# A change to a kernel

A Trainium2 kernel in raw Bass. Each change is traced through the code before it is run; then its result is given, and at the end why.

## The inputs

From the reference program:

~~~python
kernel_name = 'mk_vit_tower_d1_tok_img256_r4_5d82d7'
~~~

The reference program's inputs, by name, type and shape:

~~~text
x: float32 [64, 64, 64, 3]
L0_tok_fc0_w: float32 [3, 32]
L0_tok_fc0_b: float32 [32]
L0_tok_sw0: float32 [32, 32, 20, 20]
L0_tok_cw0: float32 [32, 32]
L0_tok_cb0: float32 [32]
L0_tok_sw1: float32 [32, 32, 20, 20]
L0_tok_cw1: float32 [32, 32]
L0_tok_cb1: float32 [32]
L0_tok_sw2: float32 [32, 32, 20, 20]
L0_tok_cw2: float32 [32, 32]
L0_tok_cb2: float32 [32]
L0_tok_sw3: float32 [32, 32, 20, 20]
L0_tok_cw3: float32 [32, 32]
L0_tok_cb3: float32 [32]
L0_tok_fc1_w: float32 [32, 64]
L0_tok_fc1_b: float32 [64]
L0_tok_fc2_w: float32 [64, 1]
L0_tok_fc2_b: float32 [1]
L0_attn_W_Q: float32 [64, 64]
L0_attn_W_K: float32 [64, 64]
L0_attn_W_V: float32 [64, 64]
L0_ffn_gate_w: float32 [64, 64]
L0_ffn_lattice_weights: float32 [64, 64, 64]
L0_ffn_out_w: float32 [64, 64]
L0_ffn_out_b: float32 [64]
L0_ffn_ln_g: float32 [64]
L0_ffn_ln_b: float32 [64]
~~~

## The kernel

This version passes the check below. Parts that the changes do not touch are left out, as marked.

~~~python
from collections import Counter
from contextlib import ExitStack
import math
import numpy as np
import concourse.bass as bass
from concourse import mybir
F32 = mybir.dt.float32
F32R = mybir.dt.float32r
ALU = mybir.AluOpType
ACT = mybir.ActivationFunctionType
AX_X = mybir.AxisListType.X
IMAGES, HH, WW = 64, 64, 64
CH = 32
MODES = 20
LAYERS = 4
PAIRS = IMAGES // 2
QUARTERS = 4
RING = 4
IN_RING = 2
PAD_N = 96
MIXES = MODES // 2
MIX_STEPS = MIXES
RING_W = 3
GROUP = 16
HID = 64
IN_CH = 4
LIFT_E = 32 // IN_CH
SLOT = 1024
SLOTS = 4
TOKENS = IMAGES * HH
TILES = TOKENS // 128
D = 64
EXPERTS = 64
TOP_K = 6
EPS = 1e-5
CHUNKS = 4
# ... lines 37 to 40 left out
def dft_constants():
# ... lines 42 to 45 left out
    cos, sin = np.cos(angle), np.sin(angle)
    twice = np.where(k == 0, 1.0, 2.0)
    fwd_w = np.zeros((4, 32, 2, 2, 32))
    for wh in range(2):
        w = slice(32 * wh, 32 * wh + 32)
        fwd_w[:, :, wh, 0, :MODES] = norm * twice * cos[w]
        fwd_w[:, :, wh, 1, :MODES] = -norm * twice * sin[w]
    fwd_h = np.zeros((2, 2, 2, 32, 2, 2, 32))
    inv_h = np.zeros((2, 2, 2, 32, 2, 2, 32))
    for parity in range(2):
        for ph in range(2):
            for n in range(32):
                outer, inner, r, s = 2 * ph + n // 16, n // 4 % 4, n // 2 % 2, n % 2
                a, b = (outer, inner) if parity == 0 else (inner, outer)
                h = 32 * s + 8 * a + 2 * b + r
                for kh in range(MODES):
                    at = kh // 2 * 2
                    fwd_h[parity, :, 0, n, ph, kh % 2, at] = cos[h, kh]
                    fwd_h[parity, :, 0, n, ph, kh % 2, at + 1] = -sin[h, kh]
                    fwd_h[parity, :, 1, n, ph, kh % 2, at] = sin[h, kh]
                    fwd_h[parity, :, 1, n, ph, kh % 2, at + 1] = cos[h, kh]
        for p in range(4):
            for n in range(32):
                half, s, q, r = n // 16, n // 8 % 2, n // 2 % 4, n % 2
                if p // 2 != half:
                    continue
                a, b = (p, q) if parity == 0 else (q, p)
                h = 32 * s + 8 * a + 2 * b + r
                for kh in range(MODES):
                    at = kh // 2 * 2
                    inv_h[parity, :, kh % 2, at, p % 2, 0, n] = cos[h, kh]
# ... lines 77 to 95 stand in the diff
def attention_constants():
    f = np.float32
    gamma, scale_base = 0.96875, 512.0
    even = np.arange(0, D, 2, dtype=f)
    inv_freq = (f(1.0) / f(10000.0) ** (even / f(D))).astype(f)
    pos = np.arange(HH, dtype=f)
    ang = pos[:, None] * inv_freq[None, :]
    sin, cos = np.sin(ang), np.cos(ang)
    base = (even + f(0.4 * D)) / f(1.4 * D)
    scale = base[None, :] ** (pos[:, None] / f(scale_base))
    rope = np.zeros((128, 4, D), f)
    for k, sc in enumerate((scale, 1.0 / scale)):
        for image in range(2):
            rows = slice(image * HH, image * HH + HH)
            rope[rows, 2 * k, 0::2] = cos * sc
            rope[rows, 2 * k, 1::2] = cos * sc
            rope[rows, 2 * k + 1, 0::2] = -sin * sc
            rope[rows, 2 * k + 1, 1::2] = sin * sc
    decay = np.zeros((128, 128), f)
    for image in range(2):
        for m in range(HH):
            n = np.arange(m, HH)
            decay[image * HH + m, image * HH + n] = gamma ** (n - m)
    select = np.zeros((4, 2, EXPERTS // 4, EB // 4, 2, D), f)
    for e in range(EXPERTS // 4):
        select[:, :, e, e // 2, e % 2, :] = 1.0
    return rope.reshape(128, -1), decay, select.reshape(128, -1)
def flat(t):
    names = " ".join("abcd"[:len(t.shape) - 1])
    return t.rearrange(f"p {names} -> p ({names})") if len(t.shape) > 2 else t
def across(t, n):
    return t.rearrange("p (a k) -> p a k", a=1).broadcast_to([t.shape[0], n, t.shape[1]])
def along(t, n):
    return t.rearrange("p (k a) -> p k a", a=1).broadcast_to([t.shape[0], t.shape[1], n])
class Front:
    def __init__(self, ctx, nc):
        self.modes = ctx.enter_context(nc.sbuf_tensor("modes", [128, IMAGES, MODES // 2, 32], F32))
        self.space, self.at = flat(self.modes[:]), 0
# ... lines 134 to 143 left out
        self.rows = self.part(2, 512)
# ... lines 145 to 149 left out
    def part(self, *shape):
        n = math.prod(shape)
        self.at += n
        names = "abc"[:len(shape)]
        sizes = dict(zip(names, shape))
        del sizes["a"]
        return self.space[:, self.at - n:self.at].rearrange(f"p ({' '.join(names)}) -> p {' '.join(names)}", **sizes)
def store_rows(queue, front, h_dram, g, quarters=range(4)):
    queue.wait_ge(front.rows_set, g + 1)
    dst = h_dram.rearrange("(g i) (s a u r) w -> g a s i u (r w)", i=GROUP, s=2, a=4, u=2)
    for a in quarters:
        for s in range(2):
            queue.dma_start(dst[g, a, s], front.rows[a * 32:(a + 1) * 32, g % 2, s * 256:(s + 1) * 256]).then_inc(
                front.h_stored[g], 16)
def load_tokens(sp, front, h_dram, c):
    src = h_dram.rearrange("(t x) h w -> x h t w", x=2)
    tiles = slice(c * CT, (c + 1) * CT)
    for x in range(2):
        sp.dma_start(front.h[x * HH:(x + 1) * HH, tiles], src[x][:, tiles]).then_inc(front.h_in[c], 16)
def tower(nc, banks, front, ident, ident_in, k_ident, h_dram, wqkv, k_rope, k_decay, x, x_turned, fc0, fc0_t, sw, cwt, cb, fc1_w, fc1_b, fc2_w, fc2_b,
          k_fwd_w, k_fwd_h, k_inv_h, k_inv_w, k_lift_mask):
    act_dram = nc.dram_tensor("act_scratch", (PAIRS, 128, 2 * 4 * 256), F32, kind="Internal").ap()
    with ExitStack() as ctx:
        def sb(name, shape, dt=F32):
            return ctx.enter_context(nc.sbuf_tensor(name, shape, dt))
        def sem(name):
# ... lines 176 to 186 stand in the diff
        conv_b = sb("conv_b", [128, LAYERS])
        w1 = sb("w1", [128, HID])
        b1 = sb("b1", [128, 1])
        w2 = sb("w2", [128, 2])
        w2_at = sb("w2_at", [128, GROUP * 34])
        b2 = sb("b2", [128, 1])
        mode_w = sb("mode_w", [128, RING_W, 2, MODES // 2, 2 * CH])
# ... lines 194 to 196 left out
        turned_h = sb("turned_h", [128, 2, 2, 1024])
        modes = front.modes
        in_modes = flat(act_c[:])[:, 0:2 * QUARTERS * (MODES // 2) * 32].rearrange(
            "p (i k m) -> p i k m", i=2 * QUARTERS, m=32)
        turned_k = sb("turned_k", [128, 2, MODES * CH])
        fc0_span = flat(turned_k[0:CH])[:, 0:LIFT_E * 132]
        fc0_cols = fc0_span[:, 0:LIFT_E * 128].rearrange("c (e n) -> c e n", n=128)
        fc0_places = fc0_span.rearrange("c (e n) -> c e n", n=132)[:, :, 0:128].rearrange(
            "c e (p m) -> c e p m", p=4)[:, :, :, 0:IN_CH]
        inv_out = sb("inv_out", [128, 2, 2, 2, 2, 4, CH, 2])
        unit = [inv_out[:, b].rearrange("p i a s b o r -> p (i a s b o r)").rearrange("p (a n) -> p a n", a=4)
                for b in range(2)]
        unit += [flat(xin[:, 0]).rearrange("p (a n) -> p a n", a=4)]
# ... lines 210 to 229 left out
        act_turned = sem("act_turned")
        w_done = sem("w_done")
        w_turned = sem("w_turned")
        h_done = sem("h_done")
        modes_set = sem("modes_set")
        lifted = sem("lifted")
# ... lines 236 to 250 left out
        lift_consts = [(mask[:, :], k_lift_mask), (fc0_rows[:, :], fc0)]
        rest = [(flat(inv_h[:]), k_inv_h), (inv_w[:, :], k_inv_w)]
        rest += [(conv_b[p * CH:(p + 1) * CH], cb) for p in range(4)]
        rest += [(w1[p * CH:(p + 1) * CH], fc1_w) for p in range(4)]
# ... lines 255 to 259 left out
        block = ctx.enter_context(nc.Block())
        def forward(f, t):
            return QUARTERS + (f - 1) * PAIRS + t
        def after_turn(f, t):
            return (f - 1) * PAIRS + t + 1
        def after_w_turned(n, ph):
            return 2 * n + ph + 1
# ... lines 267 to 275 left out
            return 16 * ((l - 1) * (PAIRS // IN_RING) + t // IN_RING + 1)
        def after_set(l, t):
            return l * PAIRS + t + 1
        def after_store(l, t):
            return 16 * (l * (PAIRS // RING) + t // RING + 1)
# ... lines 281 to 286 stand in the diff
            shared = slice(0, 1) if n % 2 else slice(3, 4)
            own = slice(1, 4) if n % 2 else slice(0, 3)
            return shared, own
        @block.sync
        def _(sp):
            def load_mode_w(l, pair):
                n = l * (MIXES // 2) + pair
                if n >= RING_W:
                    sp.wait_ge(mixed, 2 * (n - RING_W) + 2)
                sp.dma_start(flat(mode_w[:, n % RING_W]), sw[l, pair]).then_inc(mode_w_in[n % RING_W], 16)
            def load_act(l, t):
# ... lines 298 to 301 left out
                else:
                    sp.wait_ge(summed, after_out(0, PAIRS - 1 - LIFT_E * (1 - t), 0))
                sp.wait_ge(act_stored[t % RING], after_store(l - 1, t))
                sp.dma_start(flat(xin[:, t % IN_RING]), act_dram[t]).then_inc(act_in[t % IN_RING], 16)
            def load_head(t):
                if t >= RING:
                    sp.wait_ge(fc1_done, 2 * (t - RING) + 2)
                    sp.wait_ge(act_stored[t % RING], after_store(LAYERS - 1, t))
                else:
                    sp.wait_ge(act_stored[t % RING], after_store(LAYERS - 1, t + PAIRS - RING))
                sp.dma_start(flat(act_c[:, t % RING]), act_dram[t]).then_inc(head_in[t % RING], 16)
            sp.dma_start(flat(turned_w[:, 0, 0]), x_turned[0, :, 0:1024]).then_inc(first_half_in, 16)
            sp.dma_start(flat(fwd_w[:]), k_fwd_w).then_inc(fwd_w_in, 16)
            sp.dma_start(flat(turned_w[:, 0, 1]), x_turned[0, :, 1024:2048]).then_inc(xturned_in[0], 16)
            sp.dma_start(flat(turned_w[:, 1]), x_turned[1]).then_inc(xturned_in[1], 16)
            sp.dma_start(flat(fwd_h[:]), k_fwd_h).then_inc(fwd_h_in, 16)
            for q in range(2, QUARTERS):
                sp.wait_ge(w_done, q - 1)
                sp.dma_start(flat(turned_w[:, q % 2]), x_turned[q]).then_inc(xturned_in[q % 2], 16)
            for dst, src in rest:
                sp.dma_start(dst, src).then_inc(rest_in, 16)
# ... lines 323 to 325 left out
            for q in range(2):
                sp.dma_start(flat(xin[:, q]), x[q]).then_inc(xin_in[q], 16)
            for l in range(LAYERS):
# ... lines 329 to 333 left out
                for t in range(PAIRS):
                    if l == 0 and t % LIFT_E == LIFT_E - 1:
                        sp.wait_ge(summed, after_out(0, t, 1))
                    if l == 0 and t % LIFT_E == LIFT_E - 1 and t // LIFT_E + 2 < QUARTERS:
                        q = t // LIFT_E + 2
                        sp.dma_start(flat(xin[:, q % 2]), x[q]).then_inc(xin_in[q % 2], 16)
# ... lines 340 to 346 left out
            for t in range(RING, PAIRS):
                load_head(t)
                if t == RING:
                    sp.wait_ge(inv_h_done, after_inverse(LAYERS - 1, PAIRS - 1))
                    sp.dma_start(front.w, wqkv).then_inc(front.front_in, 16)
                    sp.dma_start(flat(front.rope), k_rope).then_inc(front.front_in, 16)
# ... lines 353 to 359 left out
        @block.tensor
        def _(pe):
            taken = Counter()
            def take(sem, value):
                pe.wait_ge(sem, value - taken[sem.name])
            def give_back(sem, count):
                pe.nop().then_inc(sem, -count)
            def warm_up(n):
                for _ in range(n):
                    nc.tensor.matmul(banks[:, 1, 384:512], w2_at[:, 0:128], w2_at[:, 0:128], start=True, stop=True)
            def dft_w(n):
                for wh in range(2):
                    if n == 0 and wh == 1:
                        pe.wait_ge(xturned_in[0], 16)
                    for i in range(2):
                        for p in range(4):
                            mm = nc.tensor.matmul(banks[i * 64:(i + 1) * 64, 4 + p, :],
                                                  fwd_w[p * 32:(p + 1) * 32, wh, :],
                                                  turned_w[p * 32:(p + 1) * 32, n % 2, wh, i, :],
                                                  start=(wh == 0), stop=(wh == 1))
                mm.then_inc(w_done, 1)
# ... lines 381 to 394 stand in the diff
                if n >= 2:
                    pe.wait_ge(lift_out, n - 1)
# ... lines 397 to 406 stand in the diff
                    pe.wait_ge(lift_out, PAIRS)
                else:
                    take(modes_set, forward(l, PAIRS - 1) + 1)
                for u in range(MIX_STEPS):
                    n = l * (MIXES // 2) + u // 2
                    if u % 2 == 0:
                        pe.wait_ge(mode_w_in[n % RING_W], 16 * (n // RING_W + 1))
                    if u >= 2:
                        pe.wait_ge(mix_out["act"], after_mix(l, u - 2))
                        pe.wait_ge(mix_out["dve"], after_mix(l, u - 2))
# ... lines 417 to 425 stand in the diff
                    mm.then_inc(mixed, 1)
            def inverse_h(l, t):
                take(modes_turned, after_inverse(l, t))
# ... lines 429 to 441 stand in the diff
                    take(inv_turned, after_inv_turned(l, t, 1))
                    take(act_high, after_set(l, t - 1))
                else:
                    pe.wait_ge(mix_out["dve"], after_mix(l, MIX_STEPS - 1))
                if l == 0:
                    pe.wait_ge(xin_in[t // LIFT_E % 2], 16 * (t // (2 * LIFT_E) + 1))
                else:
                    take(act_in[t % IN_RING], after_load(l, t))
                for q in range(4):
                    for p in range(4):
                        rows_p = slice(p * 32, (p + 1) * 32)
                        w = first_w[rows_p, t % LIFT_E, :] if l == 0 else conv_w[rows_p, l, :]
                        src = xin[rows_p, (t // LIFT_E if l == 0 else t) % IN_RING, :, q, :]
                        nc.tensor.matmul(banks[q * 32:(q + 1) * 32, p, :], w, src, start=True, stop=False,
# ... lines 456 to 462 stand in the diff
                        for s in range(2):
                            for half in range(2):
                                for odd in range(2):
                                    rows, at = slice(odd * 64, (odd + 1) * 64), i * 256 + r * 128 + s * 64
                                    mm = nc.tensor.matmul(
                                        banks[half * 64:(half + 1) * 64, 2 * two + odd, at:at + 64],
                                        inv_out[rows, t % 2, i, two, s, 2 * half:2 * half + 2, :, r].rearrange(
                                            "p b o -> p (b o)"),
                                        inv_w[rows, :], start=False, stop=True, skip_group_check=True)
                mm.then_inc(summed, 1)
            def step(l, j):
                last = l == LAYERS - 1
                if j + 1 < PAIRS:
                    if j >= 3 and not last:
                        take(w_turned, after_w_turned(forward(l + 1, j - 3), 1))
                    else:
                        take(inv_turned, after_inv_turned(l, j, 1))
                    inverse_h(l, j + 1)
                if j >= 4 and not last:
                    take(modes_set, forward(l + 1, j - 4) + 1)
                conv(l, j)
                inverse_w(l, j, 0)
                if j >= 2 and not last:
                    take(act_turned, after_turn(l + 1, j - 2))
                    if j + 1 < PAIRS:
                        take(inv_turned, after_inv_turned(l, j + 1, 1))
                    dft_w(forward(l + 1, j - 2))
                inverse_w(l, j, 1)
                if j >= 3 and not last:
                    take(act_low, after_set(l, j))
                    dft_h(forward(l + 1, j - 3), (l + 1) % 2)
            def steps(l, first, count):
                rounds = count // 2
                used = [(act_high, 2), (inv_turned, 4), (modes_turned, 2), (act_in[0], 16), (act_in[1], 16)]
                if l < LAYERS - 1:
                    used += [(act_low, 2), (act_turned, 2), (w_turned, 4), (modes_set, 2)]
# ... lines 499 to 512 left out
            for e in range(LIFT_E):
                mm = nc.tensor.matmul(banks[:, 3, e * CH:(e + 1) * CH], fc0_cols[:, e, :], conv_w[0:CH, 0, :],
                                      start=True, stop=True)
            mm.then_inc(first_w_filled, 1)
            warm_up(1)
            pe.wait_ge(fwd_h_in, 16)
            for q in range(QUARTERS):
                if q + 1 < QUARTERS:
                    pe.wait_ge(xturned_in[(q + 1) % 2], 16 * ((q + 1) // 2 + 1))
                    take(w_turned, after_w_turned(q, 1))
# ... lines 523 to 533 left out
            for l in range(LAYERS):
                mix(l)
                last = l == LAYERS - 1
# ... lines 537 to 550 left out
                if not last:
                    parity = (l + 1) % 2
# ... lines 553 to 562 left out
                    take(modes_set, ends[0])
                    dft_h(ends[1], parity)
                    take(modes_set, ends[0] + 1)
                    dft_h(ends[2], parity, at=2)
                    keep_busy(2, 4)
            take(act_high, after_set(LAYERS - 1, PAIRS - 1))
            pe.wait_ge(w2_set, 1)
            for n in range(IMAGES + 2):
                if n < IMAGES:
# ... lines 572 to 575 left out
                    for u in range(2):
                        for a in range(4):
                            mm = nc.tensor.matmul(
                                banks[u * HID:(u + 1) * HID, head_bank(n, a), :], w1[a * CH:(a + 1) * CH, :],
                                act_c[a * CH:(a + 1) * CH, n // 2 % RING, n % 2, 2 * u:2 * u + 2, :].rearrange(
                                    "p b m -> p (b m)"), start=True, stop=True)
                    mm.then_inc(fc1_done, 1)
                if n > 1:
# ... lines 584 to 586 left out
                    if i == 0 and done > 0:
                        pe.wait_ge(front.rows_set, done // GROUP)
                    for a in range(4):
                        mm = nc.tensor.matmul(banks[a * 32:(a + 1) * 32, 7, :], w2_at[:, i * 32:i * 32 + 32],
                                              unit[done % 3][:, a, :], start=(i == 0), stop=(i == GROUP - 1),
# ... lines 592 to 600 stand in the diff
            return dst, src
        @block.gpsimd
        def _(pool):
            nc.gpsimd.memset(modes[:, :, :, MODES:32], 0.0).then_inc(pads_zeroed, 1)
        @block.vector
        def _(dve):
            def turn_act(f, t):
                dve.wait_ge(act_ready, after_set(f - 1, t))
                if t >= 2:
                    dve.wait_ge(w_done, forward(f, t - 2) + 1)
                for wh in range(2):
                    src = act_c[:, t % RING].rearrange("p i q m -> p (i q m)").rearrange(
                        "p (n s w) -> p n s w", s=2, w=WW)[:, :, :, wh * 32:(wh + 1) * 32]
                    dst = turned_w[:, t % 2, wh].rearrange("p i (n c s) -> p (i n) s c", c=CH, s=2)
                    last = nc.vector.transpose(dst, src)
                last.then_inc(act_turned, 1)
            def turn_w(n):
                dve.wait_ge(w_done, n + 1)
                for ph in range(2):
                    if n >= 2 and ph == 0:
                        dve.wait_ge(h_done, n - 1)
# ... lines 622 to 643 stand in the diff
            nc.vector.memset(fc0_span, 0.0)
            nc.vector.memset(w2[:], 0.0)
            dve.drain().then_inc(zeroed, 1)
            dve.wait_ge(zeroed, 1)
            dve.wait_ge(first_consts_in, 32)
            nc.vector.tensor_copy(fc0_places, fc0_few[:].rearrange("c (a b k) -> c a b k", a=1, b=1).broadcast_to(
# ... lines 650 to 661 stand in the diff
                for u in range(MIX_STEPS - 1):
                    dve.wait_ge(mixed, after_mix(l, u))
                    nc.vector.tensor_copy(*mix_part(u, 1)).then_inc(mix_out["dve"], 1)
                dve.wait_ge(mixed, after_mix(l, MIX_STEPS - 1))
                nc.vector.tensor_copy(*mix_part(MIX_STEPS - 1, 1, slice(0, 4))).then_inc(few_set["dve"], 1)
# ... lines 667 to 670 left out
                nc.vector.tensor_copy(*mix_part(MIX_STEPS - 1, 1, slice(4, IMAGES))).then_inc(mix_out["dve"], 1)
# ... lines 672 to 676 left out
                for j in range(PAIRS):
                    if j + 1 < PAIRS:
                        turn_inverse(l, j + 1)
                    if not last and j >= 1:
                        turn_act(l + 1, j - 1)
                    if not last and j >= 2:
# ... lines 683 to 700 stand in the diff
                ins.then_inc(chain, 1)
                dve.wait_ge(chain, steps[0])
            squares = flat(turned_k[:])[:, 0:CT * D].rearrange("p (t d) -> p t d", d=D)
            dve.wait_ge(rest_in, REST)
            nc.vector.tensor_copy(w2_at[:].rearrange("p (i k) -> p i k", i=GROUP)[:, :, 0:2],
                                  across(w2[:, :], GROUP)).then_inc(w2_set, 1)
            for g in range(IMAGES // GROUP):
# ... lines 708 to 710 left out
                nc.vector.tensor_scalar(front.rows[:, g % 2, :].rearrange("p (s r w) -> p r s w", s=2, r=4),
                                        banks[:, 7, :].rearrange("p (r s w) -> p r s w", r=4, s=2), b2[:, 0:1], None,
                                        ALU.add).then_inc(front.rows_set, 1)
                if g < IMAGES // GROUP - 1:
                    tiles = slice(g * CT, (g + 1) * CT)
# ... lines 716 to 718 left out
        @block.scalar
        def _(act):
            act.dma_start(fc0_few[:], fc0_t).then_inc(first_consts_in, 16)
            act.dma_start(flat(conv_w[:]), cwt).then_inc(first_consts_in, 16)
            for dst, src in lift_consts:
                act.dma_start(dst, src).then_inc(lift_in, 16)
            act.wait_ge(first_w_filled, 1)
            nc.scalar.copy(flat(first_w[:]), banks[:, 3, 0:LIFT_E * CH]).then_inc(first_w_set, 1)
            for n in range(PAIRS):
                act.wait_ge(lifted, n + 1)
# ... lines 729 to 734 stand in the diff
                for u in range(MIX_STEPS - 1):
                    act.wait_ge(mixed, after_mix(l, u))
                    nc.scalar.copy(*mix_part(u, 0)).then_inc(mix_out["act"], 1)
                act.wait_ge(mixed, after_mix(l, MIX_STEPS - 1))
                nc.scalar.copy(*mix_part(MIX_STEPS - 1, 0, slice(0, 4))).then_inc(few_set["act"], 1)
                nc.scalar.copy(*mix_part(MIX_STEPS - 1, 0, slice(4, IMAGES))).then_inc(mix_out["act"], 1)
                for t in range(PAIRS):
                    if l > 0 or t >= RING:
                        before = (l, t - RING) if t >= RING else (l - 1, t + PAIRS - RING)
                        act.wait_ge(act_stored[t % RING], after_store(*before))
                        if before[0] < LAYERS - 1:
                            act.wait_ge(w_done, forward(before[0] + 1, before[1]) + 1)
                    for two in range(2):
                        at = slice(2 * two, 2 * two + 2)
                        act.wait_ge(summed, after_out(l, t, two))
                        nc.scalar.activation(act_c[:, t % RING, :, at, :].rearrange("p i q m -> p q i m"),
# ... lines 751 to 757 stand in the diff
                    act.wait_ge(fc2_done, n - 2)
                for part in unit_parts(n):
                    at = slice(head_bank(n, part.start), head_bank(n, part.stop))
                    nc.scalar.activation(unit[n % 3][:, part, :], banks[:, at, :], ACT.Gelu,
                                         bias=b1[:, 0:1]).then_inc(unit_set, 1)
def centre(nc, link, src, centred, squares, stats):
    link(nc.vector.tensor_reduce(stats[:, 0, :], src, AX_X, ALU.add))
    link(nc.vector.tensor_scalar(stats[:, 1, :], stats[:, 0, :], -1.0 / D, None, ALU.mult))
    link(nc.vector.tensor_tensor(centred, src, along(stats[:, 1, :], D), ALU.add))
# ... lines 767 to 801 left out
GUARD = 3.0e38
# ... lines 803 to 821 left out
def transformer(nc, slots, ident, front, h_dram, level_dram, gate_t, lattice, out_wt, out_b, ln_g, ln_b, k_select, out):
    with ExitStack() as ctx:
        def sb(name, shape, dt=F32):
            return ctx.enter_context(nc.sbuf_tensor(name, shape, dt))
        def sem(name):
            return ctx.enter_context(nc.semaphore(name))
# ... lines 828 to 887 left out
        spread = [sem(f"ex_spread{half}") for half in range(2)]
# ... lines 889 to 910 left out
        block = ctx.enter_context(nc.Block())
# ... lines 912 to 918 left out
        def _(sp):
            last = CHUNKS - 1
            store_rows(sp, front, h_dram, last, range(2))
            sp.wait_ge(h_stored[last], H_STORES)
# ... lines 923 to 926 left out
            sp.dma_start(flat(lattice_w[:]), lattice).then_inc(lattice_in, 16)
            for half in range(2):
                sp.dma_start(out_w[half * D:(half + 1) * D, :], out_wt).then_inc(weights_in, 16)
# ... lines 930 to 952 left out
        def _(pe):
# ... lines 954 to 961 left out
            def turn(s, rows, tile_of):
                for j in range(CT):
                    mm = nc.tensor.transpose(s[0:rows, j * 128:(j + 1) * 128], tile_of(j), ident[:, :])
                mm.then_inc(filled, 1)
# ... lines 966 to 972 left out
            def project_qkv(c, i, busy=0):
# ... lines 974 to 976 left out
                for j in range(4):
                    at = (4 * i + j) * 128
                    mm = nc.tensor.matmul(s[:, j * 256:j * 256 + 3 * D], normed_t[:, c % 2, at:at + 128],
                                          w[:, :], start=True, stop=True)
                mm.then_inc(filled, 1)
# ... lines 982 to 985 left out
            def score(c, busy=0):
# ... lines 987 to 989 left out
                for j in range(CT):
                    at = slice(j * 128, j * 128 + 128)
                    mm = nc.tensor.matmul(s[:, at], qk_t[:, c % 2, 1, at], qk_t[:, c % 2, 0, at],
                                          start=True, stop=True)
                mm.then_inc(filled, 1)
            def attend(c, busy=0):
                s = slot_of("attend", c, 0, busy)
                wait_moved("scores", c)
                for j in range(CT):
                    mm = nc.tensor.matmul(s[:, j * D:(j + 1) * D], ret_t[:, c % 2, j, :],
                                          qkv[:, c % 2, j, 2 * D:3 * D], start=True, stop=True)
                mm.then_inc(filled, 1)
# ... lines 1002 to 1006 left out
            def gate(c, busy=0):
                s = slot_of("gate", c, 0, busy)
                wait_moved("y_turn", c)
                for j in range(CT):
                    at = (c * CT + j) * 128
                    mm = nc.tensor.matmul(s[:, j * 128:j * 128 + PAD_N], y_t[:, at:at + 128], gate_w[:, :],
                                          start=True, stop=True)
                mm.then_inc(filled, 1)
# ... lines 1015 to 1021 left out
            def spread_half(N, half):
                i, g = DVE_BLOCKS.index(N), N // EB
                if i >= PB:
                    pe.wait_ge(weigh, 2 * (i - PB) + half + 1)
                at, r = g * SLOT + half * 512, PAIR_OF[N] // (EB // 4)
                rows = slice(r * 32, (r + 1) * 32)
                nc.tensor.matmul(slots[:, i % PB, half * 512:(half + 1) * 512],
                                 select[rows, PAIR_OF[N] % (EB // 4), :], halves_t[rows, at:at + 512],
                                 start=True, stop=True).then_inc(spread[half], 1)
            def gather(N):
# ... lines 1032 to 1040 left out
                for j in range(2):
                    mm = nc.tensor.matmul(slots[j * D:(j + 1) * D, SLOTS - 1, g % 2 * 512:g % 2 * 512 + 512],
                                          lattice_w[:, PAIR_OF[N], :], weighted[N % WB][:, j * 512:(j + 1) * 512],
                                          start=(n == 0), stop=(n == EB - 1))
                mm.then_inc(gathered, 1)
            def project(g):
                pe.wait_ge(mixed_out, g + 1)
                for half in range(2):
                    rows = slice(half * D, half * D + D)
                    if half == 1:
                        pe.wait_ge(projected_half, g + 1)
                    for j in range(4):
                        at = g % 2 * 512 + (4 * half + j) * D
                        mm = nc.tensor.matmul(slots[:, SLOTS - 1, at:at + D], mixed[rows, g, j * 128:(j + 1) * 128],
                                              out_w[rows, :], start=True, stop=True)
                    mm.then_inc(projected if half else projected_half, 1)
# ... lines 1057 to 1126 left out
        def _(dve):
# ... lines 1128 to 1141 left out
            def norm_x(c):
                dve.wait_ge(x_root, c + 1)
                invert_root(nc, link, stats_x[:, c])
                nc.vector.tensor_tensor(normed[:, c], centred_x[:, c],
                                        along(stats_x[:, c, 2], D), ALU.mult).then_inc(normed_set, 1)
            def cross(c):
# ... lines 1148 to 1152 left out
                for k in range(2):
# ... lines 1154 to 1157 left out
                    for r in range(2):
                        table = rope[:, 2 * k + 1, :].rearrange("p (i r) -> p i r", r=2)[:, :, r]
                        last = nc.vector.tensor_tensor(swapped[:, :, :, r], pairs[:, :, :, 1 - r],
# ... lines 1161 to 1167 left out
            def decay_scores(c):
                s = slot_of("scores", c)
                nc.vector.tensor_tensor(ret_t[:, c % 2], s.rearrange("p (t n) -> p t n", t=CT),
                                        across(decay[:, :], CT), ALU.mult).then_inc(moved["dve"], 1)
# ... lines 1172 to 1179 left out
            def norm_y(c):
                dve.wait_ge(y_root, c + 1)
                invert_root(nc, link, stats_y[:, c % 2])
                nc.vector.tensor_tensor(y2[:, tiles_of(c), 0, :], centred_y[:, c % 2],
                                        along(stats_y[:, c % 2, 2], D), ALU.mult).then_inc(y_set, 1)
            def rank(c):
                wait_moved("gate", c)
                for t in range(CT):
                    last = nc.vector.max(top[:, t, :], logits[:, c % 2, t, 0:EXPERTS])
# ... lines 1189 to 1193 left out
            def take(c):
                dve.wait_ge(shifted, c + 1)
                link(nc.vector.memset(top[:, :, TOP_K:8], GUARD))
                for t in range(CT):
                    last = nc.vector.match_replace(taken[:, t, :], top[:, t, :], logits[:, c % 2, t, :], -GUARD)
                link(last)
# ... lines 1200 to 1212 left out
            def weigh_half(N, half):
                i, g = DVE_BLOCKS.index(N), N // EB
                dve.wait_ge(spread[half], i + 1)
# ... lines 1216 to 1333 left out
        def _(act):
            def move(stage, c, i, dst, cols=slice(0, SLOT), rows=128):
# ... lines 1336 to 1341 left out
                nc.scalar.copy(dst, s).then_inc(moved["act"], 1)
# ... lines 1343 to 1354 left out
            def double_y(c):
                act.wait_ge(y_set, c + 1)
                nc.scalar.copy(y2[:, tiles_of(c), 1, :], y2[:, tiles_of(c), 0, :]).then_inc(y_copied, 1)
# ... lines 1358 to 1370 left out
            def round_select():
                act.wait_ge(select_in, 16)
                nc.scalar.copy(flat(select[:]), select_raw[:]).then_inc(select_set, 1)
# ... lines 1374 to 1427 left out
            for g in range(CHUNKS):
                act.wait_ge(gathered, (g + 1) * EB)
                nc.scalar.copy(mixed[:, g, :], slots[:, SLOTS - 1, g % 2 * 512:g % 2 * 512 + 512]).then_inc(
                    mixed_out, 1)
                if g < CHUNKS - 1:
                    act.wait_ge(added, g + 1)
                    for t in range(CT):
                        last = nc.scalar.activation(squares[:, 2, t], shifted_y[:, g % 2, t], ACT.Copy,
                                                    accum_out=stats_o[:, 0, t:t + 1])
                    last.then_inc(o_summed, 1)
                    act.wait_ge(o_mean, g + 1)
                    for t in range(CT):
                        last = nc.scalar.activation(centred_o[:, t], shifted_y[:, g % 2, t], ACT.Identity,
                                                    bias=stats_o[:, 1, t:t + 1])
                    last.then_inc(o_centred, 1)
                    act.wait_ge(o_centred, g + 1)
                    for t in range(CT):
                        last = nc.scalar.activation(squares[:, 2, t], centred_o[:, t], ACT.Square,
                                                    accum_out=stats_o[:, 0, t:t + 1])
                    last.then_inc(o_squared, 1)
                act.wait_ge(o_variance, g + 1)
                root(nc, stats_o[:]).then_inc(o_root, 1)
                if g < CHUNKS - 1:
                    act.wait_ge(o_inverse, g + 1)
                    for t in range(CT):
                        last = nc.scalar.activation(centred_o[:, t], centred_o[:, t], ACT.Copy,
                                                    scale=stats_o[:, 2, t:t + 1])
                    last.then_inc(o_scaled, 1)
# ... lines 1456 to 1485 left out
def build(nc, x, x_turned, fc0, fc0_t, sw, cwt, cb, fc1_w, fc1_b, fc2_w, fc2_b, wqkv, gate_t, lattice,
# ... lines 1487 to 1489 left out
    h_dram = nc.dram_tensor("h_scratch", (IMAGES, HH, WW), F32, kind="Internal").ap()
    level_dram = nc.dram_tensor("level_scratch", (EXPERTS, TOKENS), F32, kind="Internal").ap()
    with (
        nc.psum_tensor("slots", [128, SLOTS, SLOT], F32) as slots,
        nc.sbuf_tensor("ident", [128, 128], F32) as ident,
        nc.semaphore("ident_in") as ident_in,
        ExitStack() as ctx,
    ):
        banks = slots[:].rearrange("p s n -> p (s n)").rearrange("p (b n) -> p b n", n=512)
        front = Front(ctx, nc)
        tower(nc, banks, front, ident, ident_in, k_ident, h_dram, wqkv, k_rope, k_decay, x, x_turned, fc0, fc0_t, sw, cwt, cb, fc1_w, fc1_b, fc2_w, fc2_b,
              k_fwd_w, k_fwd_h, k_inv_h, k_inv_w, k_lift_mask)
        transformer(nc, slots, ident, front, h_dram, level_dram, gate_t, lattice, out_wt, out_b, ln_g, ln_b, k_select, out)
def kernel(**inputs):
    import numpy as _np
    import concourse.bacc as _bacc
    from concourse import mybir as _mybir
    from concourse.bass_utils import run_bass_kernel_spmd as _run
# ... lines 1508 to 1521 stand in the diff
    arrays = {
# ... lines 1523 to 1530 stand in the diff
        "fc2_w": f[t + "fc2_w"], "fc2_b": f[t + "fc2_b"],
        "wqkv": _np.concatenate([wq, wk, f["L0_attn_W_V"]], axis=1),
        "gate_t": f["L0_ffn_gate_w"].T,
        "lattice": f["L0_ffn_lattice_weights"].reshape(EXPERTS // 2, 2, D, D).transpose(
            1, 2, 0, 3).reshape(128, -1),
        "out_wt": f["L0_ffn_out_w"].T, "out_b": f["L0_ffn_out_b"],
        "ln_g": f["L0_ffn_ln_g"], "ln_b": f["L0_ffn_ln_b"],
        "k_fwd_w": fwd_w, "k_fwd_h": fwd_h, "k_inv_h": inv_h, "k_inv_w": inv_w, "k_lift_mask": lift_mask(),
        "k_rope": rope, "k_decay": decay, "k_select": select,
        "k_ident": _np.eye(128, dtype=_np.float32),
    }
    nc = _bacc.Bacc("TRN2", target_bir_lowering=False, num_devices=1)
    arrays = {f"in_{n}_dram": _np.ascontiguousarray(a) for n, a in arrays.items()}
    args = [nc.dram_tensor(n, a.shape, _mybir.dt.from_np(a.dtype), kind="ExternalInput").ap()
            for n, a in arrays.items()]
    out = nc.dram_tensor("out_0_dram", (IMAGES, HH, WW), _mybir.dt.float32, kind="ExternalOutput").ap()
# ... lines 1547 to 1549 left out
~~~

## The check

Each version is built for the chip and then run in the instruction-level simulator with its race detector on. The run must end, and the outputs must be finite and agree with the reference within bounds. A version can fail by a data race, a semaphore race, a deadlock, NaN or inf, wrong values, a read of memory that it has not written, or a refusal by the build. The simulator fills memory that was never written with NaN and refuses most reads of bytes that still belong to an earlier tile.

## Change 1, to the kernel above

~~~diff
--- before.py
+++ after.py
@@ -77,19 +77,22 @@
                     inv_h[parity, :, kh % 2, at, p % 2, 1, n] = sin[h, kh]
                     inv_h[parity, :, kh % 2, at + 1, p % 2, 0, n] = -sin[h, kh]
                     inv_h[parity, :, kh % 2, at + 1, p % 2, 1, n] = cos[h, kh]
+    whole_h = np.zeros((4, 32, 2, 2, 128))
+    for b in range(4):
+        whole_h[b] = inv_h.reshape(2, 2, 2, 32, 128)[:, 0].transpose(2, 0, 1, 3)
     kw = np.arange(MODES)
-    place, kwh = kw % MIXES, kw // MIXES
-    places = 16 * (kwh ^ place % 2) + place
+    kwh, b, m = kw // MIXES, kw % MIXES // 2, kw % 2
+    places = 8 * (2 * (kwh ^ b % 2) + m) + b
     inv_w = np.zeros((2, 2, 32, WW))
     inv_w[:, 0, places] = norm * cos.T
     inv_w[:, 1, places] = -norm * sin.T
     f32 = np.float32
     return (fwd_w.reshape(128, -1).astype(f32),
             fwd_h.reshape(2, 128, -1).transpose(1, 0, 2).reshape(128, -1).astype(f32),
-            inv_h.reshape(2, 128, -1).transpose(1, 0, 2).reshape(128, -1).astype(f32),
+            whole_h.reshape(128, -1).astype(f32),
             inv_w.reshape(128, -1).astype(f32))
 def lift_mask():
-    mask = np.zeros((4, LIFT_E, IN_CH, LIFT_E), np.float32)
+    mask = np.zeros((2, LIFT_E, 2 * IN_CH, LIFT_E), np.float32)
     for e in range(LIFT_E):
         mask[:, e, :, e] = 1.0
     return mask.reshape(128, -1)
@@ -176,11 +179,11 @@
             return ctx.enter_context(nc.semaphore(name))
         fwd_w = sb("fwd_w", [128, 2, 64])
         fwd_h = sb("fwd_h", [128, 2, 2, 64])
-        inv_h = sb("inv_h", [128, 2, 128])
+        inv_h = sb("inv_h", [128, 2, 2, 128])
         inv_w = sb("inv_w", [128, WW])
-        lift_w = sb("lift_w", [128, LIFT_E, CH])
+        lift_w = sb("lift_w", [128, LIFT_E, 2 * CH])
         mask = sb("lift_mask", [128, LIFT_E])
-        fc0_rows = sb("fc0_rows", [128, CH])
+        fc0_rows = sb("fc0_rows", [128, 2 * CH])
         fc0_few = sb("fc0_few", [CH, IN_CH])
         first_w = sb("first_w", [128, LIFT_E, CH])
         conv_w = sb("conv_w", [128, LAYERS, CH])
@@ -281,6 +284,11 @@
         def mix_sums(rows, side, half):
             at = 4 - 4 * side + 2 * half
             return banks[rows, at:at + 2, :].rearrange("p b n -> p (b n)")
+        def mix_place(u, side):
+            block, odd = (2 * (u // 4) + side, u // 2 % 2) if u < 8 else (4, side)
+            return 2 * block + odd
+        def modes_from(at):
+            return banks[:, at:at + 2, 0:200].rearrange("p i (k x) -> p i k x", x=MODES)
         def head_bank(n, a):
             return n % 2 * 3 + a
         def unit_parts(n):
@@ -381,14 +389,16 @@
             def dft_h(n, parity, at=0):
                 for ph in range(2):
                     take(w_turned, after_w_turned(n, ph))
-                    for i in range(2):
-                        for kwh in range(2):
-                            mm = nc.tensor.matmul(banks[kwh * 64:(kwh + 1) * 64, at + i, 0:320],
-                                                  fwd_h[i * 64:(i + 1) * 64, parity, ph, :],
-                                                  turned_h[i * 64:(i + 1) * 64, n % 2, ph,
-                                                           kwh * 320:(kwh + 1) * 320].rearrange(
-                                                      "p (b c m) -> p b m c", c=CH, m=2),
-                                                  start=(ph == 0), stop=(ph == 1))
+                    for b in range(MIXES // 2):
+                        for i in range(2):
+                            rows = slice(i * 64, (i + 1) * 64)
+                            for kwh in range(2):
+                                at_kw = kwh * 320 + b * 64
+                                mm = nc.tensor.matmul(
+                                    banks[kwh * 64:(kwh + 1) * 64, at + i, b * 40:(b + 1) * 40],
+                                    turned_h[rows, n % 2, ph, at_kw:at_kw + 64],
+                                    fwd_h[rows, parity, ph, :].rearrange("p (k x) -> p k x", k=2)[:, :, 0:MODES],
+                                    start=(ph == 0), stop=(ph == 1), skip_group_check=True)
                 mm.then_inc(h_done, 1)
             def lift(q, e):
                 n = q * LIFT_E + e
@@ -397,10 +407,10 @@
                 else:
                     pe.wait_ge(lift_w_set, 1)
                     pe.wait_ge(first_w_set, 1)
-                for b in range(4):
-                    rows_b = slice(b * 32, (b + 1) * 32)
-                    mm = nc.tensor.matmul(banks[rows_b, 2 + n % 2, 0:400], lift_w[rows_b, e, :],
-                                          in_modes[rows_b, 2 * q:2 * q + 2, :, 0:MODES], start=True, stop=True)
+                for kwh in range(2):
+                    rows = slice(kwh * 64, (kwh + 1) * 64)
+                    mm = nc.tensor.matmul(banks[rows, 2 + n % 2, 0:400], lift_w[rows, e, :],
+                                          in_modes[rows, 2 * q:2 * q + 2, :, 0:MODES], start=True, stop=True)
                 mm.then_inc(lifted, 1)
             def mix(l):
                 if l == 0:
@@ -417,9 +427,9 @@
                     for m in range(5):
                         for side in range(2):
                             for kwh in range(2):
-                                to = kwh ^ side
+                                k, kh = mix_place(u, side), u % 2 * 5 + m
+                                to = kwh ^ k // 2 % 2
                                 rows, rows_to = slice(kwh * 64, (kwh + 1) * 64), slice(to * 64, (to + 1) * 64)
-                                k, kh = u // 2 * 2 + side, u % 2 * 5 + m
                                 mm = nc.tensor.matmul(mix_sums(rows_to, side, u % 2)[:, m * 128:(m + 1) * 128],
                                                       mode_w[rows, n % RING_W, side, kh, :],
                                                       modes[rows, :, k, 2 * kh:2 * kh + 2], start=True, stop=True)
@@ -429,13 +439,15 @@
                 if t == 0:
                     pe.wait_ge(mix_out["act"], after_mix(l, MIX_STEPS - 1))
                 for i in range(2):
-                    for s in range(2):
-                        for kwh in range(2):
-                            rows = slice(kwh * 64, (kwh + 1) * 64)
-                            mm = nc.tensor.matmul(banks[s * 64:(s + 1) * 64, 4 + 2 * i + kwh, 0:320],
-                                                  inv_h[rows, l % 2, s * 64:(s + 1) * 64],
-                                                  turned_k[rows, t % 2, i * 320:(i + 1) * 320],
-                                                  start=True, stop=True)
+                    for odd in range(2):
+                        at = odd * 320 + i * 160
+                        for s in range(2):
+                            for r in range(4):
+                                rows = slice(r * 32, (r + 1) * 32)
+                                mm = nc.tensor.matmul(banks[s * 64:(s + 1) * 64, 4 + r, i * 256:i * 256 + 160],
+                                                      inv_h[rows, l % 2, odd, s * 64:(s + 1) * 64],
+                                                      turned_k[rows, t % 2, at:at + 160],
+                                                      start=(odd == 0), stop=(odd == 1), skip_group_check=True)
                 mm.then_inc(inv_h_done, 1)
             def conv(l, t):
                 if t > 0:
@@ -456,7 +468,7 @@
                                          skip_group_check=True)
             def keep_busy(n, b):
                 for _ in range(n):
-                    nc.tensor.matmul(banks[:, b, 384:512], inv_h[:, 0, :], inv_h[:, 0, :], start=True, stop=True)
+                    nc.tensor.matmul(banks[:, b, 384:512], inv_h[:, 0, 0, :], inv_h[:, 0, 0, :], start=True, stop=True)
             def inverse_w(l, t, two):
                 for i in range(2):
                     for r in range(2):
@@ -592,9 +604,9 @@
                                               skip_group_check=True)
                     mm.then_inc(fc2_done, 1)
             for _ in range(4):
-                nc.tensor.matmul(banks[:, 0, 0:128], inv_h[:, 0, :], inv_h[:, 0, :], start=True, stop=True)
+                nc.tensor.matmul(banks[:, 0, 0:128], inv_h[:, 0, 0, :], inv_h[:, 0, 0, :], start=True, stop=True)
         def mix_part(u, side, images=slice(0, IMAGES)):
-            k, half = u // 2 * 2 + side, u % 2
+            k, half = mix_place(u, side), u % 2
             dst = modes[:, images, k, half * 10:half * 10 + 10].rearrange("p i (m r) -> p i m r", r=2)
             src = mix_sums(slice(0, 128), side, half)[:, 0:640].rearrange(
                 "p (m i r) -> p i m r", i=IMAGES, r=2)[:, images]
@@ -622,22 +634,21 @@
                     src = flat(banks[:, 4 + 2 * ph:6 + 2 * ph, :]).rearrange("p (n c s) -> p c n s", c=CH, s=2)
                     dst = turned_h[:, n % 2, ph, :].rearrange("p (b c m) -> p c b m", c=CH, m=2)
                     nc.vector.transpose(dst, src).then_inc(w_turned, 1)
-            def turn_h(n, dst, at=0):
-                dve.wait_ge(h_done, n + 1)
-                src = banks[:, at:at + 2, 0:320].rearrange("p i (k c) -> p i k c", c=CH)
-                nc.vector.transpose(dst, src).then_inc(modes_set, 1)
+            def copy_first(q):
+                dve.wait_ge(h_done, q + 1)
+                nc.vector.tensor_copy(in_modes[:, 2 * q:2 * q + 2, :, 0:MODES], modes_from(0)).then_inc(modes_set, 1)
             def turn_modes(l, t):
                 if t >= 2:
                     dve.wait_ge(inv_h_done, after_inverse(l, t - 2))
                 src = modes[:, 2 * t:2 * t + 2].rearrange("p i (b k) m -> p (i b) k m", k=2)
-                dst = turned_k[:, t % 2, :].rearrange("p (n o k) -> p n k o", o=CH, k=2)
+                dst = turned_k[:, t % 2, :].rearrange("p (k n o) -> p n k o", o=CH, k=2)
                 nc.vector.transpose(dst, src).then_inc(modes_turned, 1)
             def turn_inverse(l, t):
                 dve.wait_ge(inv_h_done, after_inverse(l, t))
                 if t >= 2:
                     dve.wait_ge(summed, after_out(l, t - 2, 1))
                 for i in range(2):
-                    src = flat(banks[:, 4 + 2 * i:6 + 2 * i, :]).rearrange("p (n o k) -> p o n k", o=CH, k=2)
+                    src = banks[:, 4:8, i * 256:(i + 1) * 256].rearrange("p r (b o) -> p o r b", o=CH)
                     dst = inv_out[:, t % 2, i].rearrange("p a s b o r -> p o (a s b) r")
                     nc.vector.transpose(dst, src).then_inc(inv_turned, 1)
             nc.vector.memset(w2_at[:], 0.0).then_inc(warm_zeroed, 1)
@@ -650,12 +661,12 @@
                 [CH, LIFT_E, 4, IN_CH])).then_inc(fc0_cols_set, 1)
             turn_w(0)
             dve.wait_ge(lift_in, LIFT)
-            nc.vector.tensor_tensor(lift_w[:], across(fc0_rows[:, :], LIFT_E), along(mask[:, :], CH),
+            nc.vector.tensor_tensor(lift_w[:], across(fc0_rows[:, :], LIFT_E), along(mask[:, :], 2 * CH),
                                     ALU.mult).then_inc(lift_w_set, 1)
             for q in range(QUARTERS):
                 if q + 1 < QUARTERS:
                     turn_w(q + 1)
-                turn_h(q, in_modes[:, 2 * q:2 * q + 2])
+                copy_first(q)
             dve.wait_ge(pads_zeroed, 1)
             for l in range(LAYERS):
                 last = l == LAYERS - 1
@@ -683,18 +694,10 @@
                         turn_w(forward(l + 1, j - 2))
                     if j + 3 < PAIRS:
                         turn_modes(l, j + 3)
-                    if last:
-                        continue
-                    if 3 <= j < PAIRS - 1:
-                        turn_h(forward(l + 1, j - 3), modes[:, 2 * (j - 3):2 * (j - 3) + 2])
                 if not last:
                     turn_act(l + 1, PAIRS - 1)
                     turn_w(forward(l + 1, PAIRS - 2))
-                    for t in range(PAIRS - 4, PAIRS):
-                        if t == PAIRS - 2:
-                            turn_w(forward(l + 1, PAIRS - 1))
-                        turn_h(forward(l + 1, t), modes[:, 2 * t:2 * t + 2],
-                               at=2 if t in (PAIRS - 3, PAIRS - 1) else 0)
+                    turn_w(forward(l + 1, PAIRS - 1))
             steps = [0]
             def link(ins):
                 steps[0] += 1
@@ -729,6 +732,9 @@
                 nc.scalar.copy(modes[:, 2 * n:2 * n + 2, :, 0:MODES],
                                banks[:, 2 + n % 2, 0:400].rearrange(
                                    "p (s k m) -> p s k m", s=2, k=MODES // 2)).then_inc(lift_out, 1)
+            def copy_modes(f, t, at=0):
+                act.wait_ge(h_done, forward(f, t) + 1)
+                nc.scalar.copy(modes[:, 2 * t:2 * t + 2, :, 0:MODES], modes_from(at)).then_inc(modes_set, 1)
             for l in range(LAYERS):
                 if l == 0:
                     act.wait_ge(rest_in, REST)
@@ -751,7 +757,12 @@
                                              banks[:, at, :].rearrange("p q (i m) -> p q i m", i=2), ACT.Gelu,
                                              bias=conv_b[:, l:l + 1]).then_inc(act_high if two else act_low, 1)
                     act.drain().then_inc(act_ready, 1)
+                    if t >= 3 and l < LAYERS - 1:
+                        copy_modes(l + 1, t - 3)
                     act.dma_start(act_dram[t], flat(act_c[:, t % RING])).then_inc(act_stored[t % RING], 16)
+                if l < LAYERS - 1:
+                    for t in range(PAIRS - 3, PAIRS):
+                        copy_modes(l + 1, t, at=0 if t == PAIRS - 2 else 2)
             for n in range(IMAGES):
                 act.wait_ge(fc1_done, n + 1)
                 if n >= 3:
@@ -1508,14 +1519,20 @@
     f = {n: _np.asarray(a) for n, a in inputs.items()}
     t = "L0_tok_"
     half = MODES // 2
-    sw = _np.stack([f[f"{t}sw{n}"] for n in range(LAYERS)]).reshape(LAYERS, CH, CH, half, 2, 2, half)
-    sw = sw.transpose(0, 5, 4, 1, 6, 3, 2)
-    paired = _np.zeros(sw.shape[:6] + (2, CH), _np.float32)
-    for khh in range(2):
-        paired[:, :, khh, :, :, :, khh] = sw[:, :, khh]
+    sw = _np.stack([f[f"{t}sw{n}"] for n in range(LAYERS)]).reshape(LAYERS, CH, CH, half, 2, 2, half // 2, 2)
+    sw = sw.transpose(0, 6, 4, 5, 1, 7, 3, 2)
+    paired = _np.zeros(sw.shape[:6] + (half, 2, CH), _np.float32)
+    for m in range(2):
+        paired[:, :, :, :, :, m, :, m] = sw[:, :, :, :, :, m]
+    low = paired[:, 0:4].reshape((LAYERS, 2, 2) + paired.shape[2:]).transpose(0, 1, 3, 4, 5, 6, 2, 7, 8, 9)
+    low = low.reshape(LAYERS, 4, 128, -1)
+    high = paired[:, 4:5].transpose(0, 1, 3, 4, 5, 2, 6, 7, 8).reshape(LAYERS, 1, 128, -1)
+    lifted = _np.zeros((2, LIFT_E, IN_CH, 2, CH, 2), _np.float32)
     x = _np.concatenate([f["x"], _np.ones((IMAGES, HH, WW, 1), _np.float32)], axis=3)
     folded = x.reshape(QUARTERS, LIFT_E, 2, 2, 4, 4, 2, WW, IN_CH)
     fc0 = _np.concatenate([f[t + "fc0_w"], f[t + "fc0_b"][None, :]], axis=0)
+    for m in range(2):
+        lifted[:, :, :, m, :, m] = fc0
     wq, wk = f["L0_attn_W_Q"], f["L0_attn_W_K"]
     fwd_w, fwd_h, inv_h, inv_w = dft_constants()
     rope, decay, select = attention_constants()
@@ -1523,8 +1540,8 @@
         "x": folded.transpose(0, 4, 1, 8, 2, 5, 6, 3, 7).reshape(QUARTERS, 128, 2 * 4 * 256),
         "x_turned": folded.reshape(QUARTERS, LIFT_E, 2, 2, 4, 4, 2, 2, 32, IN_CH).transpose(
             0, 4, 8, 7, 2, 5, 6, 1, 9, 3).reshape(QUARTERS, 128, 2 * 2 * 512),
-        "fc0": _np.tile(fc0, (128 // IN_CH, 1)), "fc0_t": fc0.T,
-        "sw": paired.reshape(LAYERS, 128, half // 2, 2 * half * 2 * CH).transpose(0, 2, 1, 3),
+        "fc0": lifted.reshape(128, 2 * CH), "fc0_t": fc0.T,
+        "sw": _np.concatenate([low, high], axis=1),
         "cwt": _np.tile(_np.stack([f[f"{t}cw{n}"].T for n in range(LAYERS)], axis=1).reshape(CH, -1), (4, 1)),
         "cb": _np.stack([f[f"{t}cb{n}"] for n in range(LAYERS)], axis=1),
         "fc1_w": f[t + "fc1_w"], "fc1_b": f[t + "fc1_b"],
~~~

### Trace

1. Hunks in order.
   - Constants: `inv_h` becomes `whole_h` [128, 2, 2, 128], `inv_w` rows get new `places`, and the lift mask gets two halves.
   - Tiles: `inv_h` +1024 bytes, `lift_w` +1024, `fc0_rows` +128 per partition.
   - Helpers: `mix_place` and `modes_from`.
   - `dft_h`: operands swapped, a `b` loop added, banks `at`, `at+1`, columns `b*40`.
   - `lift`: two matmuls of 64 rows.
   - `mix`: `k` and `to` come from `mix_place`.
   - `inverse_h`: banks 4 to 7, two accumulated terms.
   - `keep_busy`, warm matmuls and `mix_part`: reindexed.
   - DVE: `turn_h` removed, `copy_first` added, `turn_modes` and `turn_inverse` re-laid.
   - ACT: `copy_modes` added, incrementing `modes_set`.
   - Host: `sw`, `fc0`.

2. `inv_h` constant. `reshape(2,2,2,32,128)[:,0].transpose(2,0,1,3)` gives (32, parity, khh, 128), copied to four blocks of 32 partitions. This is the shape that `inv_h[rows, l % 2, odd, s*64:...]` indexes. The space total cannot be formed, and the printed growth is 2176 bytes.

3. Layout of `turned_h`. `turn_w` stores index `b*64 + c*2 + m`, with kw = 2b + m. In `dft_h`, `at_kw = kwh*320 + b*64` reaches 576+64 = 640, which is kw 0 to 19. The stationary operand is 64 columns, so the output partition is `kwh*64 + c*2 + m`. The moving operand is 2 x 20 = 40 columns, (khh, kh', re/im). Bank columns are `b*40` to 200, and `modes_from` reads `0:200` as k = 2b + khh. Indexing closes.

4. Accumulation in `dft_h`. The loops are `ph`, then `b`, then `i`, then `kwh`, with `start=(ph == 0), stop=(ph == 1), skip_group_check=True`. Question: do the five groups `b` share a zero region while open? For i=0, kwh=0, at=0 the output is partitions 0 to 63 of bank 0, at columns 0:40, 40:80, 80:120, 120:160, 160:200. All lie in one 2 KiB bank and the same two quadrants.
   By the Trainium skill's PSUM page, a first matmul clears the written bits over the whole bank in the quadrants it writes, leaving the data. A matmul without the flag adds where the bit is set and overwrites where it is clear.
   By hand:
   - ph=0, b=0 sets bits 0:40.
   - ph=0, b=1 starts, clears 0:40 and sets 40:80.
   - This repeats until, after b=4, only 160:200 is set.
   - ph=1, b=0 has no start; the bits at 0:40 are clear, so it overwrites the ph=0 sum. b=1, 2 and 3 do the same.
   - ph=1, b=4 adds.
   So 160 of 200 columns hold only the second half of the height sum. The old code had one matmul of 320 columns per bank and quadrant pair per `ph`, hence no second start. `skip_group_check=True` does not remove the clearing. This is wrong arithmetic on every call, first at q=0.

5. Could another writer restore the bits at 0:160 between the two `ph` passes? Between them stands only `take(w_turned, ...)`, a wait. VectorE and ScalarE writes do not set bits. The fault stands.

6. `lift`. Input partition is kwh, e, in, m. The mask (2, 8, 8, 8) selects e over eight partitions. `lifted` sets `[:, :, :, m, :, m] = fc0`, so an output column is `out*2 + m`, matching step 3. `in_modes[..., 0:MODES]` is written by `copy_first` in the same 20 columns before it is read. Columns of 2 x 10 x 20 = 400 fit one bank. It closes.

7. `mix`. `mix_place`: u=0,1 gives k=0,2; u=2,3 gives 1,3; u=4,5 gives 4,6; u=6,7 gives 5,7; u=8,9 gives 8,9. All ten blocks are covered, each with two halves. Host `low` puts pair = 2*(b//2) + khh with side = b%2, and `high` puts side = khh; both match. `to = kwh ^ k // 2 % 2` is kwh ^ b%2. For u=8 both sides keep `to = kwh`, but their banks differ (4 onward against 0 onward). Output partition is `to, m, out`. It closes.

8. `inverse_h`. Loops are `i`, `odd`, `s`, `r`. In bank 4+r, quadrants s, columns `i*256`: odd=0 starts and odd=1 adds, with no other start in that bank and quadrant pair between them. The s=1 start touches other quadrants. i=1 starts only after i=0 is complete, and clearing bits leaves data. Each row tile r has its own bank. `turned_k` as `(k n o)` puts odd*320 + i*160 correctly. Sound, in contrast to step 4.

9. `turn_inverse` reads 256 columns per i, while 160 are written. Are columns 160:256 NaN? The first `dft_w` wrote banks 4 to 7 over all 512 columns and both partition halves, so the content is finite. The row position is `r*8 + b`; b=5..7 meets rows of `inv_w` that `places` leaves zero. Rows 8*(2*(kwh ^ b%2) + m) + b agree with r = 2*to + m. Closes.

10. `copy_modes` on ACT against the former DVE transpose. Iteration t copies pair t-3 after `h_done`. In step j=t, PE issues `dft_h(forward(l+1, j-3))` after `act_low` of t, which ACT has given before its copy. `turn_w` for t-3 runs in DVE iteration t-1. No cycle is seen. At t=31 pair 28 is copied from bank 0, then 29 (at 2), 30 (at 0), 31 (at 2), the same assignment as the removed tail. The tail lines that fill `ends` are left out.
    The next `conv(l, j)` takes `modes_set` for j-4, which ACT iteration j-1 supplies. Is the write to `modes` ordered after `turn_modes` of the old layer? The chain `modes_turned`, `inverse_h`, ..., `h_done` orders it. Pads 20:32 remain the pool memset, and `pads_zeroed` is awaited before `turn_modes`.

11. `modes_set` has two sources, DVE for the first four and ACT afterwards. `lift` needs the quarters before ACT ever reaches layer 1, so the increments do not mix.

12. Ranking. The `dft_h` fault is certain on every schedule and is met in the first quarter. The overwritten values are finite, so it yields no NaN. Nothing else printed fails earlier: no race, deadlock or illegal operand was found. The forecast is finite outputs that disagree with the reference, since four fifths of the height transforms lose one half of their sum.

Verdict before the run: it gives wrong values (chance of passing: 15 in 100).

### Result

The version failed with a data race.

~~~text
PsumBankConflict: PSUM bank conflict (core 0): PE WRITE(slots) and the earlier DVE READ(slots) both use PSUM bank 4, partitions 0-31, and nothing orders them: the earlier instruction is DVE instruction #241 and engine PE is only synchronized with DVE instructions through #240.
Prior Instruction I-12318 : DVE StreamTranspose wait:S[h_done]>=31 out=[dt.float32@turned_h_set:[[4096, 128], [2, 32], [64, 16], [1, 2]]] in=[dt.float32@slots_set+2048:[[4096, 128], [2, 32], [64, 16], [1, 2]]]  update:S[w_turned]++1
Current Instruction I-6596 :  PE Matmult wait:S[act_turned]>=30 out=[dt.float32@slots_set+2048:[[4096, 64], [1, 512]]] in=[dt.float32@turned_w_set+2048:[[4096, 32], [1, 512]], dt.float32@fwd_w_set:[[128, 32], [1, 64]]] start_tensor_calc=True stop_tensor_calc=False tile_size=(32, 64) tile_position=(0, 0) 
~~~

## Trying a fix

The PE write waits on `act_turned` 30: it is `dft_w(forward(l + 1, 29))`, n = 33, in step j = 31. The DVE read waits on `h_done` 31: `turn_w(32)`, ph = 0, for pair 28. DVE runs `turn_act` for pair 29, then this read, so `act_turned` 30 does not cover it. Earlier steps take `inv_turned` for j + 1, which follows the read; step 31 skips that take. Formerly `modes_set` for pair 27 came from DVE's `turn_h`, behind `turn_w(32)`; `copy_modes` moved it to ACT. Step 31 must take `w_turned` for pair 28 before `dft_w`, the direct signal. Separately, step 4 holds: five interleaved starts in `dft_h` clear one another's bits, so each group must finish its two `ph` terms before the next start.

~~~diff
--- before.py
+++ after.py
@@ -390,9 +390,10 @@
                 for ph in range(2):
                     take(w_turned, after_w_turned(n, ph))
-                    for b in range(MIXES // 2):
-                        for i in range(2):
-                            rows = slice(i * 64, (i + 1) * 64)
-                            for kwh in range(2):
-                                at_kw = kwh * 320 + b * 64
+                for b in range(MIXES // 2):
+                    for i in range(2):
+                        rows = slice(i * 64, (i + 1) * 64)
+                        for kwh in range(2):
+                            at_kw = kwh * 320 + b * 64
+                            for ph in range(2):
                                 mm = nc.tensor.matmul(
                                     banks[kwh * 64:(kwh + 1) * 64, at + i, b * 40:(b + 1) * 40],
@@ -499,4 +500,6 @@
                     if j + 1 < PAIRS:
                         take(inv_turned, after_inv_turned(l, j + 1, 1))
+                    else:
+                        take(w_turned, after_w_turned(forward(l + 1, j - 3), 1))
                     dft_w(forward(l + 1, j - 2))
                 inverse_w(l, j, 1)
~~~

Both halves of `turn_w(32)` will precede the last step's `dft_w`. DVE reaches them from `w_done` of step 30 and `h_done` of step 29, so the added wait closes no cycle. In `dft_h` both `w_turned` waits come first and every group ends before another start in its bank; the second half of `turn_w` needs nothing from the same `dft_h`. The risk is another order that `turn_h` gave, in the unprinted tail around `ends`, or a layout error that only values show. Chance of passing: 82 in 100.

The patched version passed the check.

The run confirms that the version is accepted with both hunks; neither was tested alone, and it was not run on a chip. The patch cures the race. "each group must finish its two `ph` terms" is too strong: one start per bank and quadrants, at `ph` 0, `b` 0, also serves. In the patched `step`, both halves of `w_turned` have been taken before `dft_h` is called, so taking both waits first gives up no overlap there. It can delay the first-half matmuls until after the second transpose only in a call that no such take precedes. The lines around `ends` are not printed, so the order in the tail after step 31 rests on the run and not on the printed code.

## Why change 1 failed

A wait on a compute instruction's increment also orders the signalling engine's earlier compute instructions. `take(modes_set, forward(l + 1, j - 4) + 1)` protected the last step this way: its increment came from DVE's `turn_h`, behind the `turn_w` read of the same DVE iteration. ACT's `copy_modes` gives no such order.

The Trainium skill's PSUM page has a TensorE write and a VectorE read overlapping in one bank and quadrant raise `PSUM_COLLISION` and spoil data. A chip is exposed whenever timing overlaps them; not run.

The trace in hindsight. Step 10 went wrong. It asked whether moving the copy made a cycle ("No cycle is seen") and whether `modes` was safe, but not what else PE's `modes_set` wait had ordered. It noted that `turn_w` for t-3 runs in DVE iteration t-1, then never compared it with `dft_w` at j = 31, where the guards drop out. The printed `step` and DVE loop show this. Step 12's "no race" is therefore false.

Step 4's fault is real by the PSUM page. The race was reported first, so no run shows wrong values from it. The patched version does not have it: `ph` is now the innermost loop, so both terms of a group are summed before the next start. Ranking it first assumed that the checker reports wrong values before a race met on the way.

To carry over. When a semaphore's increment moves to another engine, list every earlier instruction of the old engine that waits on it had covered. Check that each reuse of the memory those instructions touch, in PSUM or SBUF, is still ordered, above all in the first and last iterations, where conditional waits can fall away.
